# A change to a kernel

A Trainium2 kernel in Tile for eight cores. Each change is traced through the code before it is run; then its result is given, and at the end why.

## The reference

~~~python
import numpy as np
import jax
import jax.numpy as jnp
def _softmax(x, axis=-1):
    return jax.nn.softmax(x, axis=axis)
def _gelu(x):
    return jax.nn.gelu(x, approximate=True)
def _silu(x):
    return jax.nn.silu(x)
def _sigmoid(x):
    return jax.nn.sigmoid(x)
def _layernorm(x, axis=-1, eps=1e-05):
    m = jnp.mean(x, axis=axis, keepdims=True)
    v = jnp.var(x, axis=axis, keepdims=True)
    return (x - m) / jnp.sqrt(v + eps)
def _scatter_add(tgt, idx, src, axis=0):
    return tgt.at[idx].add(src)
def _segment_sum(src, seg, n):
    return jax.ops.segment_sum(src, seg, n)
kernel_name = 'mk_macaron_d1_jaxref_r8_82bf64'
def setup_float32(seed: int=0):
    np.random.seed(seed)
    _w = jnp.asarray
    def _L0_attn_setup():
        import jax, jax.numpy as jnp
        import numpy as np
        GAMMA = 0.96875
        H = 128
        B = 4
        L = 256
        key = jax.random.key(0)
        k0, k1, k2, k3, k4 = jax.random.split(key, 5)
        x = jax.random.normal(k0, (B, L, H), dtype=jnp.float32)
        weight_q = jax.random.normal(k1, (H, H), dtype=jnp.float32) / H
        weight_k = jax.random.normal(k2, (H, H), dtype=jnp.float32) / H
        weight_v = jax.random.normal(k3, (H, H), dtype=jnp.float32) / H
        theta = jax.random.normal(k4, (H,), dtype=jnp.float32) / H
        return {'x': x, 'weight_q': weight_q, 'weight_k': weight_k, 'weight_v': weight_v, 'theta': theta}
    _L0_attn_in = _L0_attn_setup()
    def _L0_ffn_setup():
        import jax, jax.numpy as jnp
        import numpy as np
        B, S, D, H, E, F, K = (2, 128, 128, 16, 8, 512, 2)
        EPS = 1e-05
        def _layernorm(x, g, b):
            mu = jnp.mean(x, axis=-1, keepdims=True)
            var = jnp.mean(jnp.square(x - mu), axis=-1, keepdims=True)
            return (x - mu) * jax.lax.rsqrt(var + EPS) * g + b
        key = jax.random.key(0)
        ks = jax.random.split(key, 12)
        w = lambda k, shape: jax.random.normal(k, shape, dtype=jnp.float32) * 0.02
        return {'x': jax.random.normal(ks[0], (B, S, D), dtype=jnp.float32), 'ln1_g': jnp.ones((D,), jnp.float32), 'ln1_b': jnp.zeros((D,), jnp.float32), 'ln2_g': jnp.ones((D,), jnp.float32), 'ln2_b': jnp.zeros((D,), jnp.float32), 'Wq': w(ks[1], (D, D)), 'Wk': w(ks[2], (D, D)), 'Wv': w(ks[3], (D, D)), 'Wo': w(ks[4], (D, D)), 'Wg': w(ks[5], (D, E)), 'W1': w(ks[6], (E, D, F)), 'b1': jnp.zeros((E, F), jnp.float32), 'W2': w(ks[7], (E, F, D)), 'b2': jnp.zeros((E, D), jnp.float32)}
    _L0_ffn_in = _L0_ffn_setup()
    _d = {'L0_attn_x': _L0_attn_in['x'], 'L0_attn_weight_q': _L0_attn_in['weight_q'], 'L0_attn_weight_k': _L0_attn_in['weight_k'], 'L0_attn_weight_v': _L0_attn_in['weight_v'], 'L0_attn_theta': _L0_attn_in['theta'], 'L0_ffn_ln1_g': _L0_ffn_in['ln1_g'], 'L0_ffn_ln1_b': _L0_ffn_in['ln1_b'], 'L0_ffn_ln2_g': _L0_ffn_in['ln2_g'], 'L0_ffn_ln2_b': _L0_ffn_in['ln2_b'], 'L0_ffn_Wq': _L0_ffn_in['Wq'], 'L0_ffn_Wk': _L0_ffn_in['Wk'], 'L0_ffn_Wv': _L0_ffn_in['Wv'], 'L0_ffn_Wo': _L0_ffn_in['Wo'], 'L0_ffn_Wg': _L0_ffn_in['Wg'], 'L0_ffn_W1': _L0_ffn_in['W1'], 'L0_ffn_b1': _L0_ffn_in['b1'], 'L0_ffn_W2': _L0_ffn_in['W2'], 'L0_ffn_b2': _L0_ffn_in['b2']}
    _x0 = _d['L0_attn_x']
    _d['L0_attn_x'] = jax.random.normal(jax.random.fold_in(jax.random.key(0), 1), (4, 1024, 128), dtype=_x0.dtype)
    del _x0
    return _d
def reference_float32(L0_attn_x, L0_attn_weight_q, L0_attn_weight_k, L0_attn_weight_v, L0_attn_theta, L0_ffn_ln1_g, L0_ffn_ln1_b, L0_ffn_ln2_g, L0_ffn_ln2_b, L0_ffn_Wq, L0_ffn_Wk, L0_ffn_Wv, L0_ffn_Wo, L0_ffn_Wg, L0_ffn_W1, L0_ffn_b1, L0_ffn_W2, L0_ffn_b2):
    def _L0_attn_ref(x, weight_q, weight_k, weight_v, theta):
        import jax, jax.numpy as jnp
        import numpy as np
        GAMMA = 0.96875
        H = 128
        B = 4
        L = 256
        Bb, Ll, Hh = x.shape
        dt = x.dtype
        seq = jnp.arange(1, Ll + 1, dtype=dt)
        zero = jnp.asarray(0.0, dtype=dt)
        thetas = jnp.exp(zero * seq[:, None] * theta[None, :])
        theta_conj = thetas
        q = jnp.matmul(x, weight_q) * thetas[None]
        k = jnp.matmul(x, weight_k) * theta_conj[None]
        v = jnp.matmul(x, weight_v)
        n = jnp.arange(Ll)
        diff = n[:, None] - n[None, :]
        D = jnp.where(diff >= 0, jnp.asarray(GAMMA, dt) ** diff.astype(dt), jnp.zeros((), dt))
        scores = jnp.einsum('bid,bjd->bij', q, k) * D[None]
        return jnp.einsum('bij,bjd->bid', scores, v)
    def _L0_ffn_ref(x, ln1_g, ln1_b, ln2_g, ln2_b, Wq, Wk, Wv, Wo, Wg, W1, b1, W2, b2):
        import jax, jax.numpy as jnp
        import numpy as np
        B, S, D, H, E, F, K = (2, 128, 128, 16, 8, 512, 2)
        EPS = 1e-05
        def _layernorm(x, g, b):
            mu = jnp.mean(x, axis=-1, keepdims=True)
            var = jnp.mean(jnp.square(x - mu), axis=-1, keepdims=True)
            return (x - mu) * jax.lax.rsqrt(var + EPS) * g + b
        Bb, Ss, Dd = x.shape
        Dh = Dd // H
        h = _layernorm(x, ln1_g, ln1_b)
        q = (h @ Wq).reshape(Bb, Ss, H, Dh)
        k = (h @ Wk).reshape(Bb, Ss, H, Dh)
        v = (h @ Wv).reshape(Bb, Ss, H, Dh)
        scores = jnp.einsum('bqhd,bkhd->bhqk', q, k) / jnp.sqrt(jnp.float32(Dh))
        attn = jax.nn.softmax(scores, axis=-1)
        ctx = jnp.einsum('bhqk,bkhd->bqhd', attn, v).reshape(Bb, Ss, Dd)
        x = x + ctx @ Wo
        m = _layernorm(x, ln2_g, ln2_b)
        xt = m.reshape(-1, Dd)
        T = xt.shape[0]
        probs = jax.nn.softmax(xt @ Wg, axis=-1)
        wts, idx = jax.lax.top_k(probs, K)
        wts = wts / jnp.sum(wts, axis=-1, keepdims=True)
        h1 = jax.nn.gelu(jnp.einsum('td,edf->etf', xt, W1) + b1[:, None, :])
        ye = jnp.einsum('etf,efd->etd', h1, W2) + b2[:, None, :]
        sel = ye[idx, jnp.arange(T)[:, None], :]
        moe_out = jnp.sum(wts[..., None] * sel, axis=1).reshape(Bb, Ss, Dd)
        return x + moe_out
    x = L0_attn_x
    x = x + 0.5 * _L0_ffn_ref(_layernorm(x, axis=-1), L0_ffn_ln1_g, L0_ffn_ln1_b, L0_ffn_ln2_g, L0_ffn_ln2_b, L0_ffn_Wq, L0_ffn_Wk, L0_ffn_Wv, L0_ffn_Wo, L0_ffn_Wg, L0_ffn_W1, L0_ffn_b1, L0_ffn_W2, L0_ffn_b2)
    x = x + _L0_attn_ref(_layernorm(x, axis=-1), L0_attn_weight_q, L0_attn_weight_k, L0_attn_weight_v, L0_attn_theta)
    x = x + 0.5 * _L0_ffn_ref(_layernorm(x, axis=-1), L0_ffn_ln1_g, L0_ffn_ln1_b, L0_ffn_ln2_g, L0_ffn_ln2_b, L0_ffn_Wq, L0_ffn_Wk, L0_ffn_Wv, L0_ffn_Wo, L0_ffn_Wg, L0_ffn_W1, L0_ffn_b1, L0_ffn_W2, L0_ffn_b2)
    return x
_drawn_inputs = setup_float32
def setup_float32(seed=0):
    import zlib
    import numpy as np
    out = dict(_drawn_inputs(seed))
    spreads = {'L0_ffn_ln1_g': (1.0, 0.6),
     'L0_ffn_ln1_b': (0.0, 0.8),
     'L0_ffn_ln2_g': (1.0, 0.6),
     'L0_ffn_ln2_b': (0.0, 0.737),
     'L0_ffn_b1': (0.0, 0.799),
     'L0_ffn_b2': (0.0, 0.444)}
    factors = {'L0_ffn_Wq': 8.0, 'L0_ffn_Wk': 8.0, 'L0_ffn_Wv': 8.0, 'L0_ffn_Wo': 8.0, 'L0_ffn_W1': 3.011}
    for name, (base, spread) in spreads.items():
        noise = np.random.default_rng([zlib.crc32(name.encode()), seed]).standard_normal(out[name].shape)
        drawn = base * np.exp(spread * noise) if base else spread * noise
        out[name] = jnp.asarray(drawn.astype(out[name].dtype))
    for name, factor in factors.items():
        out[name] = (out[name] * factor).astype(out[name].dtype)
    return out
def setup_inputs():
    return {k: jnp.asarray(v).astype(jnp.bfloat16) for k, v in setup_float32(0).items()}
def reference(**inputs):
    out = reference_float32(**{k: v.astype(jnp.float32) for k, v in inputs.items()})
    return jax.tree.map(lambda v: v.astype(jnp.bfloat16), out)
~~~

## The kernel

This version passes the check below. Parts that the changes do not touch are left out, as marked.

~~~python
# ... lines 1 to 6 stand in the diff
FR = mybir.dt.float32r
BF = mybir.dt.bfloat16
I32 = mybir.dt.int32
AF = mybir.ActivationFunctionType
ALU = mybir.AluOpType
AX = mybir.AxisListType
ET = mybir.EngineType
PSUM = bass.MemoryType.PSUM
EPS = 1e-5
GAMMA = 0.96875
SHIFT = 40.0
RL_LO, RL_HI = 1e-36, 1e30
NE = 8
def input_shard_spec():
    return {"L0_attn_x": (("core_a", "core_b"), None, None)}
def _consts():
# ... lines 23 to 29 stand in the diff
        dk.append(np.where(diff >= 0, GAMMA ** np.maximum(diff, 0).astype(np.float64), 0.0))
    grow = np.broadcast_to((GAMMA ** (i256 + 1.0))[None, :], (128, 256))
    aug = (p % 32 == 8).astype(np.float64)[:, None]
# ... lines 33 to 45 stand in the diff
    def later(self, delta, fn):
        self.seq += 1
        self.pend.append((self.step + delta, self.seq, fn))
    def chain(self, delta, fns, gap=2):
        def link(k):
            fns[k]()
            if k + 1 < len(fns):
                self.later(gap, lambda: link(k + 1))
        self.later(delta, lambda: link(0))
# ... lines 55 to 65 left out
    def run(self, items):
        n = len(items)
        def front(ix):
            ix = [items[i] for i in ix if i < n]
            for h in range(2):
                for it in ix:
                    it.front(h)
            for it in ix:
                it.act()
        front([0])
        front([1])
        self.due()
        front([2])
        if isinstance(items[0], self.serial):
            for i in range(n):
                front([i + 3])
                items[i].back(0)
                items[i].back(1)
                items[i].end()
                self.step += 1
                self.due()
            return
        for i in range(1, n + 1, 2):
            front([i + 2, i + 3])
            ix = [items[k] for k in (i - 1, i) if k < n]
            for h in range(2):
                for it in ix:
                    it.back(h)
            for it in ix:
                it.end()
            self.step += 2
            self.due()
# ... lines 98 to 107 stand in the diff
    mm = T.matmul
    with contextlib.ExitStack() as st:
# ... lines 110 to 119 stand in the diff
        xin = [cp.tile([128, 2, 128], BF, name=f"xin{c}") for c in range(4)]
# ... lines 121 to 164 stand in the diff
            load_w(nc.sync, n)
        coef = cp.tile([128, 3], F32, name="coef")
        nc.sync.dma_start(out=coef[:], in_=coef_d[bass.ds(own, 1), :, :].rearrange("o p f -> p (o f)"))
# ... lines 168 to 180 stand in the diff
        wgp = cp.tile([128, 8], FR, name="wgp")
        pt_ = cp.tile([128, 128], BF, name="pmat")
        amat = cp.tile([128, 128], BF, name="amat")
        row127 = cp.tile([1, 128], BF, name="row127")
        V.memset(row127[:], 0.0)
        V.memset(row127[:, 127:128], 1.0)
        def stats(x, tag):
            bst = wk.tile([128, 2, 6], F32, tag="bst" + tag, name="bst")
            mv = wk.tile([128, 2, 2], F32, tag="mv" + tag, name="mv")
            for t in range(2):
                V.bn_stats(bst[:, t, :], x[:, t, :])
                V.bn_aggr(mv[:, t, :], bst[:, t, :])
            return mv
        def rstd(mv, tag, forms):
            n = 2 * len(forms)
            vv = wk.tile([128, n], F32, tag="vv" + tag, name="vv")
            r = wk.tile([128, n], F32, tag="r" + tag, name="r")
            for k, (a, b) in enumerate(forms):
                V.tensor_scalar(vv[:, 2 * k:2 * k + 2], mv[:, :, 1], a, b, ALU.mult, ALU.add)
            G.tensor_tensor(r[:], vv[:], mhalf.broadcast_to([128, n]), op=ALU.pow)
            return r
        ONE, TWO = (1.0, EPS), (1.0 + EPS, EPS * EPS)
        def normalize(dst, x, mv, r):
            for t in range(2):
                V.tensor_scalar(dst[:, t, :], x[:, t, :], mv[:, t, 0:1], r[:, t:t + 1], ALU.subtract, ALU.mult)
        def transp(n, fp):
            p = misc([128, 256], n.dtype, "pT")
            for t in range(2):
                T.transpose(p[:, 128 * t:128 * t + 128], n[:, t, :], idf if fp else idb[:])
            return p
        def exchange(src, dst, pat):
            with tc.collective(replica_groups=groups, shared_outs=[dst], sems=1) as cc:
                inc = cc.remote_dma_broadcast_einops(dst, src, remote_sem=cc.sems[0], repeat=pat)
                cc.wait_inc(cc.sems[0], inc, acquire=[dst])
        def proj_kq(g, c, hT):
            p = misc([128, 2, 256], name="pkq")
            mm(p[:, 0, :], wkp[:, g].rearrange("p h c -> p (h c)"), hT, start=True, stop=True)
            mm(p[:, 1, :], wqp[:, g].rearrange("p h c -> p (h c)"), hT, start=True, stop=True)
            V.tensor_scalar(KT[g][c][:], p[:, 0, :], kb, None, ALU.add)
            V.tensor_scalar(QT[g][c][:], p[:, 1, :], 8.0 ** -0.5, qb, ALU.mult, ALU.add)
        def proj_k(g, c, hT):
            p = misc([128, 256], name="pk")
            mm(p[:], wkp[:, g].rearrange("p h c -> p (h c)"), hT, start=True, stop=True)
            V.tensor_scalar(KT[g][c][:], p[:], kb, None, ALU.add)
        def proj_v(c, hT):
            p = misc([128, 2, 128], name="pv_")
            for t in range(2):
                mm(p[:, t, :], hT[:, 128 * t:128 * t + 128], wvr[:], start=(t == 0), stop=True, skip_group_check=True)
            V.tensor_copy(vaug[c][:, :, :, 0:8], p[:].rearrange("p t (h d) -> p t h d", d=8))
        pipe = Pipe()
        pipe.serial = ()
        class FFN:
            def __init__(self, f):
                self.f = f
                t = lambda n, shape, dt, **k: [wk.tile(shape, dt, tag=f"{n}{c}", name=f"{n}{f}{c}", **k) for c in range(2)]
                self.acc = t("acc", [128, 2, 128], F32)
# ... lines 237 to 243 stand in the diff
                self.__dict__.update(locals())
            def front(self, h):
                if h == 0:
                    self.sp = ps.tile([128, 2, 2, 256], F32, tag="S", bufs=3, name="sp")
                for j in range(2):
                    r = 32 * (2 * self.hp + j)
                    mm(self.sp[:, j, h, :], KT[self.g][self.ch][r:r + 9, 128 * h:128 * h + 128], QT[self.g][self.c][r:r + 9, :],
                       start=True, stop=True)
            def act(self):
                self.pt = wk.tile([128, 2, 2, 256], BF, tag="pt", bufs=5, name="pt")
                S.activation(self.pt[:], self.sp[:], AF.Exp)
            def back(self, h):
                F, g = self.F, self.g
                if self.first and h == 0 and self.hp == 0:
                    F.pv = ps.tile([128, 256], F32, tag="pv", name="pv")
                for j in range(2):
                    hd = 2 * self.hp + j
                    mm(F.pv[32 * hd:32 * hd + 32, :], vaug[self.ch][:, h, 4 * g + hd, :], self.pt[:, j, h, :],
                       start=(self.first and h == 0), stop=(self.last and h == 1), skip_group_check=True)
            def end(self):
                if not (self.last and self.hp == 1):
# ... lines 265 to 271 stand in the diff
                    V.tensor_tensor(u[:], F.pv[:], prev[:], op=ALU.add)
# ... lines 273 to 291 stand in the diff
                for g in range(4):
                    for k, ch in enumerate(chs):
                        for hp in range(2):
                            items.append(Att(F, c, g, ch, hp, k == 0, k == len(chs) - 1, fresh, final, safe))
            return items
        class Moe:
            def __init__(self, F, c, e):
                self.__dict__.update(locals())
            def front(self, h):
                if h == 0:
                    self.sp = ps.tile([128, 4, 256], F32, tag="S", bufs=3, name="hp")
                for q in (2 * h, 2 * h + 1):
                    mm(self.sp[:, q, :], w1p[:, self.e, 128 * q:128 * q + 128], self.F.mT[self.c][:], start=True, stop=True)
            def act(self):
                self.h1 = wk.tile([128, 4, 256], BF, tag="h1", bufs=4, name="h1")
                S.activation(self.h1[:], self.sp[:], AF.Gelu_apprx_tanh)
            def back(self, h):
                if h == 0:
                    self.y = ps.tile([128, 2, 128], F32, tag="pv", name="y")
                for q in (2 * h, 2 * h + 1):
                    for t in range(2):
                        mm(self.y[:, t, :], self.h1[:, q, 128 * t:128 * t + 128], w2[:, 4 * self.e + q, :],
                           start=(q == 0 and t == 0), stop=(q == 3), skip_group_check=True)
                if h == 1:
                    acc, w = self.F.acc[self.c], self.F.w[self.c]
                    for t in range(2):
                        V.scalar_tensor_tensor(acc[:, t, :], self.y[:, t, :], w[:, t, self.e:self.e + 1], acc[:, t, :], op0=ALU.mult, op1=ALU.add)
            def end(self):
                pass
        pipe.serial = Moe
        def post(F, c):
            s = {}
            def p1():
                wo = misc([128, 2, 128], name="wo")
                for g in range(4):
                    for t in range(2):
                        mm(wo[:, t, :], F.cx[c][:, g, 128 * t:128 * t + 128], wop[:, g, :],
                           start=(g == 0 and t == 0), stop=(g == 3), skip_group_check=True)
                x2 = s["x2"] = wk.tile([128, 2, 128], F32, tag="x2", name="x2")
# ... lines 331 to 341 stand in the diff
                lp = misc([128, 2, 8], name="lp")
                for t in range(2):
                    mm(lp[:, t, :], F.mT[c][:, 128 * t:128 * t + 128], wgp[:], start=(t == 0), stop=True, skip_group_check=True)
                lg = wk.tile([128, 2, 8], F32, tag="lg", name="lg")
                V.tensor_copy(lg[:], lp[:])
                top = wk.tile([128, 2, 8], F32, tag="top", name="top")
                for t in range(2):
                    V.max(top[:, t, :], lg[:, t, :])
                sm = wk.tile([128, 2], F32, tag="sm", name="sm")
                V.tensor_tensor(sm[:], top[:, :, 0], top[:, :, 1], op=ALU.add)
                z = wk.tile([128, 2, 8], F32, tag="z", name="z")
                msk = wk.tile([128, 2, 8], F32, tag="msk", name="msk")
                for t in range(2):
                    V.tensor_scalar(z[:, t, :], lg[:, t, :], 2.0, sm[:, t:t + 1], ALU.mult, ALU.subtract)
                    V.tensor_scalar(msk[:, t, :], lg[:, t, :], top[:, t, 1:2], 0.25, ALU.is_ge, ALU.mult)
                S.activation(z[:], z[:], AF.Tanh, scale=0.5)
                V.scalar_tensor_tensor(F.w[c][:], z[:], 1.0, msk[:], op0=ALU.add, op1=ALU.mult)
            def p4():
                p = misc([8, 256], name="pw")
                for t in range(2):
                    T.transpose(p[:, 128 * t:128 * t + 128], F.w[c][:, t, :], idf)
                wT = s["wT"] = wk.tile([8, 256], BF, tag="wT", name="wT")
                V.tensor_copy(wT[:], p[:])
            def p5():
                p = misc([128, 2, 128], name="pb")
                for t in range(2):
                    mm(p[:, t, :], s["wT"][:, 128 * t:128 * t + 128], b2[:], start=(t == 0), stop=True, skip_group_check=True)
# ... lines 369 to 383 stand in the diff
                for c in range(2):
                    for g in range(4):
                        for t in range(2):
                            mt = wk.tile([128, 128], F32, tag="mt", name="mt")
                            V.memset(mt[:], 0.0)
                            for hd in range(4):
                                r = 32 * hd
                                sp = ps.tile([128, 2, 2, 256], F32, tag="S", bufs=3, name="spx")
                                for ch in range(4):
                                    mm(sp[:, ch // 2, ch % 2, :], QT[g][c][r:r + 8, 128 * t:128 * t + 128], KT[g][ch][r:r + 8, :],
                                       start=True, stop=True)
                                mx = wk.tile([128, 1], F32, tag="mx", name="mx")
                                V.tensor_reduce(mx[:], sp[:].rearrange("p a b q -> p (a b q)"), axis=AX.X, op=ALU.max)
                                V.tensor_scalar(mt[:, r + 8:r + 9], mx[:], -1.0, SHIFT, ALU.mult, ALU.add)
                            p = misc([128, 128], name="pmt")
                            T.transpose(p[:], mt[:], idf)
                            V.tensor_tensor(QT[g][c][:, 128 * t:128 * t + 128], QT[g][c][:, 128 * t:128 * t + 128], p[:], op=ALU.add)
# ... lines 401 to 444 stand in the diff
            V.tensor_scalar(pt_[:], idb[:], g2, s[:, 0:1], ALU.mult, ALU.add)
            V.tensor_copy(pt_[:, 127:128], bb2)
            p = misc([128, 8], name="pg")
            mm(p[:], pt_[:], wg[:], start=True, stop=True)
            V.tensor_copy(wgp[:], p[:])
        def w_prep(e):
            p = misc([128, 512], name="pw1")
            mm(p[:], pt_[:], w1[:, e, :], start=True, stop=False)
            mm(p[:], row127[:], b1[:, e, :], start=False, stop=True)
            V.tensor_copy(w1p[:, e, :], p[:])
        aT = {}
        def a_prep(n):
            p = misc([128, 128], BF, "pa")
            T.transpose(p[:], wn[n][:], idb[:])
            aT[n] = cp.tile([128, 128], BF, name="t_" + n)
            V.tensor_copy(aT[n][:], p[:])
        def a_prep2():
            p = misc([128, 128], name="pa2")
            mm(p[:], aT["attn_weight_q"][:], aT["attn_weight_k"][:], start=True, stop=True)
            V.tensor_copy(amat[:], p[:])
# ... lines 465 to 471 stand in the diff
        fallback(F0)
        pidv = V.partition_id()
        pa, pb = pidv // 2, 1 - pidv % 2
        def partner(all_):
            return all_[:].rearrange("p (a b) f -> p a b f", b=2)[:, bass.ds(pa, 1), bass.ds(pb, 1), :].rearrange("p a b f -> p (a b f)")
        F1 = FFN(1)
        F1.x = [None, None]
        F1.x1 = [cp.tile([128, 2, 128], F32, name=f"x1b_{c}") for c in range(2)]
        R = [{}, {}]
        def retention(c):
            s = R[c]
            acc = F0.acc[c]
            def r1():
                mv = stats(acc, "r")
                r = rstd(mv, "r", [ONE])
                s["n"] = wk.tile([128, 2, 128], BF, tag="rn", name="rn")
                normalize(s["n"], acc, mv, r)
            def r2():
                p = transp(s["n"], False)
                s["nT"] = wk.tile([128, 256], BF, tag="nT", name="nT")
                V.tensor_copy(s["nT"][:], p[:])
            def r3():
                p = misc([128, 2, 128], name="vps")
                for t in range(2):
                    mm(p[:, t, :], s["nT"][:, 128 * t:128 * t + 128], wn["attn_weight_v"][:], start=(t == 0), stop=True, skip_group_check=True)
                vd = s["vd"] = wk.tile([128, 2, 128], BF, tag="vd", name="vd")
# ... lines 498 to 501 left out
            def r4():
# ... lines 503 to 509 left out
            def r5():
# ... lines 511 to 516 left out
            def r6():
                p = misc([128, 2, 256], name="sps")
                for t in range(2):
                    mm(p[:, t, :], s["nT"][:, 128 * t:128 * t + 128], s["qT"][:], start=True, stop=True)
                s["sd"] = wk.tile([128, 512], BF, tag="sd", name="sd")
                V.tensor_tensor(s["sd"][:], p[:].rearrange("p t q -> p (t q)"), DK, op=ALU.mult)
            def r7():
                s["nr"] = cp.tile([128, 128], BF, name=f"nr{c}")
                V.tensor_copy(s["nr"][:], partner(s["nall"]))
                ss = s["ss"] = wk.tile([128, 128], BF, tag="ss", name="ss")
                if c == 0:
                    V.tensor_scalar(ss[:], s["nr"][:], coef[:, 0:1], None, ALU.mult)
                else:
                    a = wk.tile([128, 128], F32, tag="ssa", name="ssa")
                    V.tensor_scalar(a[:], R[0]["nst"][:], GAMMA ** 256, None, ALU.mult)
                    V.scalar_tensor_tensor(a[:], R[0]["nr"][:], coef[:, 1:2], a[:], op0=ALU.mult, op1=ALU.add)
                    V.scalar_tensor_tensor(ss[:], s["nr"][:], coef[:, 2:3], a[:], op0=ALU.mult, op1=ALU.add)
                p = misc([128, 2, 128], name="rps")
                for tq in range(2):
                    for tk in range(2):
                        mm(p[:, tq, :], s["sd"][:, 256 * tk + 128 * tq:256 * tk + 128 * tq + 128], s["vt"][:, tk, :],
                           start=(tq == 0 and tk == 0), stop=False, skip_group_check=True)
                for tq in range(2):
                    mm(p[:, tq, :], s["qd"][:, 128 * tq:128 * tq + 128], ss[:], start=False, stop=True, skip_group_check=True)
                xB = s["xB"] = cp.tile([128, 2, 128], F32, name=f"xB{c}")
                V.tensor_tensor(xB[:], acc[:], p[:], op=ALU.add)
                F1.x[c] = xB[:]
                mv = stats(xB, "h")
# ... lines 545 to 557 stand in the diff
            for d, f in zip(steps, fns):
# ... lines 559 to 579 stand in the diff
        pipe.run([Moe(F1, 0, e) for e in range(NE)])
        pipe.flush()
        fallback(F1)
        ov = outs[0].rearrange("b (c h p t) d -> c h p b (t d)", c=2, h=2, t=2)
        def output(c):
            yo = cp.tile([128, 256], BF, name=f"yo{c}")
            V.tensor_copy(yo[:], F1.acc[c][:].rearrange("p t d -> p (t d)"))
            yall = cp.tile([128, 8, 256], BF, name=f"yall{c}")
            exchange(yo[:], yall[:], "R p f -> S p R f")
# ... lines 589 to 591 left out
        pipe.run([Moe(F1, 1, e) for e in range(NE)])
        pipe.flush()
        output(1)
~~~

## The check

Each version is built for the chip and then run in the instruction-level simulator with its race detector on. The run must end, and the outputs must be finite and agree with the reference within bounds. A version can fail by a data race, a semaphore race, a deadlock, NaN or inf, wrong values, a read of memory that it has not written, or a refusal by the build. The simulator fills memory that was never written with NaN and refuses most reads of bytes that still belong to an earlier tile. Tile gives a tile its slot at its first write; tiles of one tag take their slots in the order in which the code first writes them, while other ready work may be reordered; a deadlock over slots is found when the kernel is built.

## Change 1, to the kernel above

~~~diff
--- before.py
+++ after.py
@@ -1,6 +1,5 @@
 import contextlib
 import numpy as np
-import ml_dtypes
 import concourse.bass as bass
 from concourse import mybir
 F32 = mybir.dt.float32
@@ -23,7 +22,7 @@
     p = np.arange(128)
     i256 = np.concatenate([2 * p, 2 * p + 1])
     ident = np.eye(128)
-    esel = (p[:, None] == (32 * (p[None, :] // 32) + 8)).astype(np.float64)
+    esel = (p[:, None] == (32 * np.arange(4)[None, :] + 8)).astype(np.float64)
     dk = []
     for tk in range(2):
         diff = i256[None, :] - (2 * p + tk)[:, None]
@@ -33,13 +32,13 @@
     e127 = (p == 127).astype(np.float64)[:, None]
     one = np.ones((128, 1))
     cols = [-SHIFT * aug, aug, e127, 1 - e127, -e127, -0.5 * one, one, 0 * one,
-            GAMMA ** (255.0 - 2 * p)[:, None], GAMMA ** (254.0 - 2 * p)[:, None]]
-    c0 = np.concatenate([ident] + cols, axis=1)
-    c1 = np.concatenate([esel] + dk + [grow], axis=1)
+            GAMMA ** (255.0 - 2 * p)[:, None], GAMMA ** (254.0 - 2 * p)[:, None], EPS * EPS * one]
+    c0 = np.concatenate([ident] + cols + [esel], axis=1)
+    c1 = np.concatenate(dk + [grow], axis=1)
     coef = np.zeros((2, 128, 3))
     coef[0, :] = [0.0, 1.0, 0.0]
     coef[1, :] = [1.0, GAMMA ** 512.0, 1.0]
-    return c0.astype(np.float32), c1.astype(np.float32), ident.astype(ml_dtypes.bfloat16), coef.astype(np.float32)
+    return c0.astype(np.float32), c1.astype(np.float32), coef.astype(np.float32)
 class Pipe:
     def __init__(self):
         self.step, self.seq, self.pend = 0, 0, []
@@ -98,10 +97,9 @@
 def kernel(tc, ins, outs):
     nc = tc.nc
     V, S, G, T = nc.vector, nc.scalar, nc.gpsimd, nc.tensor
-    c0_np, c1_np, idb_np, coef_np = _consts()
+    c0_np, c1_np, coef_np = _consts()
     c0_d = nc.inline_tensor(c0_np, name="c0d")
     c1_d = nc.inline_tensor(c1_np, name="c1d")
-    idb_d = nc.inline_tensor(idb_np, name="idbd")
     coef_d = nc.inline_tensor(coef_np, name="coefd")
     groups = [list(range(8))]
     I = {k[3:]: v for k, v in ins.items()}
@@ -110,10 +108,17 @@
         cp = st.enter_context(tc.tile_pool(name="cp", bufs=1))
         wk = st.enter_context(tc.tile_pool(name="wk", bufs=2))
         ps = st.enter_context(tc.tile_pool(name="ps", bufs=1, space=PSUM))
-        st.enter_context(tc.manual_schedule(engines={ET.PE, ET.Activation}))
+        st.enter_context(tc.manual_schedule(engines={ET.PE, ET.Activation, ET.DVE}))
         def misc(shape, dtype=F32, name="mi"):
             return ps.tile(shape, dtype, tag="misc", name=name)
-        S.preload_act_table_set("exp_and_others")
+        wn = {}
+        def load_w(e, n):
+            wn[n] = cp.tile([128, 128], BF, name="w_" + n)
+            e.dma_start(out=wn[n][:], in_=I[n][:, :])
+        c0 = cp.tile([128, 143], F32, name="c0")
+        nc.scalar.dma_start(out=c0[:], in_=c0_d[:])
+        load_w(nc.scalar, "ffn_Wk")
+        load_w(nc.scalar, "ffn_Wq")
         pid = nc.sync.partition_id()
         own = pid % 2
         oth = 1 - own
@@ -121,44 +126,32 @@
         for c in range(4):
             o = (own, oth)[c // 2]
             nc.sync.dma_start(out=xin[c][:], in_=I["attn_x"][0, bass.ds(o * 256 + 512 * (c % 2), 256), :].rearrange("(p t) d -> p t d", t=2))
-        wn = {}
-        def load_w(e, n):
-            wn[n] = cp.tile([128, 128], BF, name="w_" + n)
-            e.dma_start(out=wn[n][:], in_=I[n][:, :])
-        c0 = cp.tile([128, 138], F32, name="c0")
-        nc.scalar.dma_start(out=c0[:], in_=c0_d[:])
+        load_w(nc.scalar, "ffn_Wv")
+        S.preload_act_table_set("natural_log_exp_and_others")
         vecs = cp.tile([4, 128], BF, name="vecs")
         for i, n in enumerate(("ffn_ln1_g", "ffn_ln1_b", "ffn_ln2_g", "ffn_ln2_b")):
             G.dma_start(out=vecs[i:i + 1, :], in_=I[n][None, :])
-        idb = cp.tile([128, 128], BF, name="idb")
-        nc.scalar.dma_start(out=idb[:], in_=idb_d[:])
-        load_w(nc.scalar, "ffn_Wq")
-        load_w(nc.scalar, "ffn_Wk")
-        load_w(nc.scalar, "ffn_Wv")
-        c1 = cp.tile([128, 896], F32, name="c1")
-        nc.sync.dma_start(out=c1[:], in_=c1_d[:])
         idf = c0[:, 0:128]
         qb, kb, e127, m127, ne127, mhalf, onec, zero = (c0[:, 128 + i:129 + i] for i in range(8))
         gv = [c0[:, 136 + t:137 + t] for t in range(2)]
-        DK = c1[:, 128:640]
-        grow = c1[:, 640:896]
+        eps2c = c0[:, 138:139]
+        w1 = cp.tile([128, NE, 512], BF, name="w1")
+        w2 = cp.tile([128, NE * 4, 128], BF, name="w2")
+        w1v = I["ffn_W1"].rearrange("e d f -> d e f")
+        w2v = I["ffn_W2"].rearrange("e (c f) d -> f (e c) d", f=128)
+        for e in range(0, NE, 2):
+            nc.sync.dma_start(out=w1[:, e:e + 2, :], in_=w1v[:, e:e + 2, :])
+        c1 = cp.tile([128, 768], F32, name="c1")
+        nc.sync.dma_start(out=c1[:], in_=c1_d[:])
+        DK = c1[:, 0:512]
+        grow = c1[:, 512:768]
         wop = cp.tile([128, 4, 128], BF, name="wop")
-        G.memset(wop[:], 0.0)
-        wov = I["ffn_Wo"].rearrange("(g hh d) n -> hh d g n", g=4, hh=4)
-        for hh in range(4):
-            nc.sync.dma_start(out=wop[32 * hh:32 * hh + 8, :, :], in_=wov[hh])
         wg = cp.tile([128, 8], BF, name="wg")
         nc.sync.dma_start(out=wg[:], in_=I["ffn_Wg"][:, :])
         b1 = cp.tile([1, NE, 512], BF, name="b1")
         nc.sync.dma_start(out=b1[:], in_=I["ffn_b1"][None, :, :])
         b2 = cp.tile([8, 128], BF, name="b2")
         nc.sync.dma_start(out=b2[:], in_=I["ffn_b2"][:, :])
-        w1 = cp.tile([128, NE, 512], BF, name="w1")
-        w2 = cp.tile([128, NE * 4, 128], BF, name="w2")
-        w1v = I["ffn_W1"].rearrange("e d f -> d e f")
-        w2v = I["ffn_W2"].rearrange("e (c f) d -> f (e c) d", f=128)
-        for e in range(0, NE, 2):
-            nc.sync.dma_start(out=w1[:, e:e + 2, :], in_=w1v[:, e:e + 2, :])
         for e in range(0, NE, 2):
             nc.sync.dma_start(out=w2[:, 4 * e:4 * e + 8, :], in_=w2v[:, 4 * e:4 * e + 8, :])
         for n in ("attn_weight_q", "attn_weight_k", "attn_weight_v"):
@@ -168,13 +161,21 @@
         wqp = cp.tile([128, 4, 4, 32], FR, name="wqp")
         wkp = cp.tile([128, 4, 4, 32], FR, name="wkp")
         wvr = cp.tile([128, 128], FR, name="wvr")
-        esel = cp.tile([128, 128], FR, name="esel")
+        esel = cp.tile([128, 4], FR, name="esel")
+        idr = cp.tile([128, 128], FR, name="idr")
+        idb = cp.tile([128, 128], BF, name="idb")
+        zb = cp.tile([128, 1], BF, name="zb")
+        V.memset(zb[:], 0.0)
         vecT = cp.tile([128, 4], F32, name="vecT")
         g1, bb1, g2, bb2 = (vecT[:, i:i + 1] for i in range(4))
         vaug = [cp.tile([128, 2, 16, 32], BF, name=f"vaug{c}") for c in range(4)]
         for c in range(4):
             G.memset(vaug[c][:], 0.0)
             G.memset(vaug[c][:, :, :, 8:9], 1.0)
+        G.memset(wop[:], 0.0)
+        wov = I["ffn_Wo"].rearrange("(g hh d) n -> hh d g n", g=4, hh=4)
+        for hh in range(4):
+            nc.sync.dma_start(out=wop[32 * hh:32 * hh + 8, :, :], in_=wov[hh])
         KT = [[cp.tile([128, 256], FR, name=f"KT{g}{c}") for c in range(4)] for g in range(4)]
         QT = [[cp.tile([128, 256], FR, name=f"QT{g}{c}") for c in range(2)] for g in range(4)]
         w1p = cp.tile([128, NE, 512], FR, name="w1p")
@@ -237,7 +238,7 @@
                 self.mT = t("mT", [128, 256], FR, bufs=1)
                 self.w = t("w", [128, 2, 8], F32)
                 self.cx = t("cx", [128, 4, 256], BF, bufs=1)
-                self.rr = wk.tile([128, 16], F32, tag="rr", name=f"rr{f}")
+                self.rr = wk.tile([128, 8, 8], F32, tag="rr", name=f"rr{f}")
                 self.u = {}
         class Att:
             def __init__(self, F, c, g, ch, hp, first, last, fresh, final, safe):
@@ -265,7 +266,7 @@
                     return
                 F, g, c, key = self.F, self.g, self.c, (self.c, self.g)
                 prev = F.u.get(key)
-                u = wk.tile([128, 256], FR if self.final else F32, tag="u" if self.final else f"up{g}", name="u")
+                u = wk.tile([128, 256], FR if self.final else F32, tag="u" if self.final else f"up{g}", bufs=3 if self.final else 2, name="u")
                 if self.fresh:
                     V.tensor_copy(u[:], F.pv[:])
                 else:
@@ -273,19 +274,25 @@
                 F.u[key] = u
                 if not self.final:
                     return
-                def norm():
-                    lb = misc([128, 256], name="lb")
-                    mm(lb[:], esel[:], u[:], start=True, stop=True)
-                    rl = wk.tile([128, 256], F32, tag="rl", name="rl")
-                    V.reciprocal(rl[:], lb[:])
-                    V.tensor_tensor(F.cx[c][:, g, :], u[:], rl[:], op=ALU.mult)
-                    if not self.safe:
-                        k = 4 * c + g
-                        V.tensor_reduce(F.rr[:, k:k + 1], rl[:], axis=AX.X, op=ALU.max)
-                        V.tensor_reduce(F.rr[:, 8 + k:9 + k], rl[:], axis=AX.X, op=ALU.min)
-                pipe.later(2, norm)
+                n = {}
+                def norm1():
+                    lp = misc([128, 2, 4], name="lT")
+                    for t in range(2):
+                        mm(lp[:, t, :], u[:, 128 * t:128 * t + 128], esel[:], start=(t == 0), stop=True, skip_group_check=True)
+                    rT = n["rT"] = wk.tile([128, 2, 4, 32], FR, tag="rT", name="rT")
+                    k = 4 * c + g
+                    rr = F.rr[:, k, :] if not self.safe else wk.tile([128, 8], F32, tag="rrs", name="rrs")[:]
+                    V.reciprocal(rr, lp[:].rearrange("p t h -> p (t h)"))
+                    V.tensor_copy(rT[:].rearrange("p t h d -> p (t h) d"), rr.unsqueeze(2).broadcast_to([128, 8, 32]))
+                def norm2():
+                    rl = misc([128, 2, 128], name="rl")
+                    for t in range(2):
+                        mm(rl[:, t, :], n["rT"][:, t].rearrange("p h d -> p (h d)"), idr[:], start=(t == 0), stop=True, skip_group_check=True)
+                    V.tensor_tensor(F.cx[c][:, g, :], u[:], rl[:].rearrange("p t q -> p (t q)"), op=ALU.mult)
+                pipe.later(2, norm1)
+                pipe.later(4, norm2)
                 if g == 3:
-                    pipe.chain(4, post(F, c))
+                    pipe.chain(6, post(F, c))
         def att_items(F, passes, safe=False):
             items = []
             for c, chs, fresh, final in passes:
@@ -331,11 +338,12 @@
                 V.tensor_tensor(x2[:], F.x1[c][:], wo[:], op=ALU.add)
                 mv = stats(x2, "p")
                 r = rstd(mv, "p", [ONE])
-                n = s["n"] = wk.tile([128, 2, 128], F32, tag="np", name="np")
-                normalize(n, x2, mv, r)
+                s["n"] = wk.tile([128, 2, 128], F32, tag="np", name="np")
+                s["ln"] = (s["n"], x2, mv, r)
                 V.scalar_tensor_tensor(F.acc[c][:].rearrange("p t d -> p (t d)"), x2[:].rearrange("p t d -> p (t d)"), 0.5,
                                        F.x[c].rearrange("p t d -> p (t d)"), op0=ALU.mult, op1=ALU.add)
             def p2():
+                normalize(*s["ln"])
                 p = transp(s["n"], True)
                 V.tensor_scalar(F.mT[c][:], p[:], m127, e127, ALU.mult, ALU.add)
             def p3():
@@ -369,15 +377,16 @@
                 V.tensor_tensor(F.acc[c][:], F.acc[c][:], p[:], op=ALU.add)
             return [p1, p2, p3, p4, p5]
         def check_flag(F):
-            ok = wk.tile([128, 16], F32, tag="ok", name="ok")
-            V.tensor_scalar(ok[:, 0:8], F.rr[:, 0:8], RL_HI, None, ALU.is_le)
-            V.tensor_scalar(ok[:, 8:16], F.rr[:, 8:16], RL_LO, None, ALU.is_ge)
-            p = misc([1, 16], name="okp")
+            ok = wk.tile([128, 128], F32, tag="ok", name="ok")
+            rr = F.rr[:].rearrange("p a b -> p (a b)")
+            V.tensor_scalar(ok[:, 0:64], rr, RL_HI, None, ALU.is_le)
+            V.tensor_scalar(ok[:, 64:128], rr, RL_LO, None, ALU.is_ge)
+            p = misc([1, 128], name="okp")
             mm(p[:], onec, ok[:], start=True, stop=True)
             tot = wk.tile([1, 1], F32, tag="tot", name="tot")
             V.tensor_reduce(tot[:], p[:], axis=AX.X, op=ALU.add)
             F.fl = wk.tile([1, 1], I32, tag="fl", name="fl")
-            V.tensor_scalar(F.fl[:], tot[:], 2047.5, None, ALU.is_lt)
+            V.tensor_scalar(F.fl[:], tot[:], 16383.5, None, ALU.is_lt)
         def fallback(F):
             rv = nc.values_load(F.fl[0:1, 0:1], min_val=0, max_val=1)
             with tc.If(rv > 0):
@@ -401,44 +410,58 @@
                 pipe.run(att_items(F, [(c, (0, 1, 2, 3), True, True) for c in range(2)], safe=True))
                 pipe.flush()
                 pipe.run([Moe(F, 0, e) for e in range(NE)])
-        vp = misc([128, 4], BF, "vp")
-        T.transpose(vp[:], vecs[:], idb[0:4, 0:4])
-        V.tensor_copy(vecT[:], vp[:])
-        for dst, n in ((wkp, "ffn_Wk"), (wqp, "ffn_Wq")):
-            V.tensor_copy(dst[:].rearrange("p g h d -> p (g h d)"), zero.broadcast_to([128, 512]))
-            V.tensor_copy(dst[:, :, :, 0:8], wn[n][:].rearrange("p (g h d) -> p g h d", g=4, h=4))
-        V.tensor_copy(wvr[:], wn["ffn_Wv"][:])
         hT = [cp.tile([128, 256], FR, name=f"hT{c}") for c in range(4)]
         F0 = FFN(0)
         F0.x = [xin[c][:] for c in range(2)]
         F0.x1 = [cp.tile([128, 2, 128], F32, name=f"x1_{c}") for c in range(2)]
-        sx = {}
-        def ln_in(c):
-            mv = stats(xin[c], f"i{c}")
-            r = rstd(mv, f"i{c}", [TWO] + ([ONE] if c < 2 else []))
-            n = sx[c] = wk.tile([128, 2, 128], F32, tag=f"nin{c}", bufs=1, name=f"n{c}")
-            normalize(n, xin[c], mv, r)
-            if c < 2:
-                normalize(F0.x1[c], xin[c], mv, r[:, 2:4])
-        def tr_in(c):
-            p = transp(sx[c], True)
-            V.tensor_scalar(hT[c][:], p[:], g1, bb1, ALU.mult, ALU.add)
-        for c in range(4):
-            ln_in(c)
-        tr_in(0)
-        proj_kq(0, 0, hT[0][:])
-        V.tensor_copy(esel[:], c1[:, 0:128])
+        nin = [cp.tile([128, 2, 128], F32, name=f"nin{c}") for c in range(4)]
+        mvs = [None] * 4
         def lam(f, *a):
             return lambda: f(*a)
-        for d, f in ((0, lam(proj_kq, 1, 0, hT[0][:])), (0, lam(proj_v, 0, hT[0][:])), (0, lam(proj_kq, 2, 0, hT[0][:])),
-                     (2, lam(proj_kq, 3, 0, hT[0][:])), (2, lam(tr_in, 1)), (4, lam(proj_kq, 0, 1, hT[1][:])),
-                     (4, lam(tr_in, 2)), (6, lam(proj_v, 1, hT[1][:])), (6, lam(proj_k, 0, 2, hT[2][:])),
-                     (6, lam(tr_in, 3)), (8, lam(proj_k, 0, 3, hT[3][:])), (8, lam(proj_v, 2, hT[2][:])),
-                     (10, lam(proj_v, 3, hT[3][:]))):
+        def tr_in(c):
+            p = transp(nin[c], True)
+            V.tensor_scalar(hT[c][:], p[:], g1, bb1, ALU.mult, ALU.add)
+        for dst in (wkp, wqp):
+            V.tensor_copy(dst[:].rearrange("p g h d -> p (g h d)"), zb[:].broadcast_to([128, 512]))
+        mvs[0] = stats(xin[0], "i0")
+        ra = cp.tile([128, 2], F32, name="ra")
+        S.activation(ra[:], mvs[0][:, :, 1], AF.Ln, bias=eps2c, scale=1.0 + EPS)
+        S.activation(ra[:], ra[:], AF.Exp, scale=-0.5)
+        S.preload_act_table_set("exp_and_others")
+        for dst, n in ((wkp, "ffn_Wk"), (wqp, "ffn_Wq")):
+            V.tensor_copy(dst[:, :, :, 0:8], wn[n][:].rearrange("p (g h d) -> p g h d", g=4, h=4))
+        V.tensor_copy(idb[:], idf)
+        vp = misc([128, 4], BF, "vp")
+        T.transpose(vp[:], vecs[:], idb[0:4, 0:4])
+        normalize(nin[0], xin[0], mvs[0], ra)
+        V.tensor_copy(vecT[:], vp[:])
+        tr_in(0)
+        V.tensor_copy(wvr[:], wn["ffn_Wv"][:])
+        mvs[1] = stats(xin[1], "i1")
+        rb = [None] * 4
+        rb[1] = rstd(mvs[1], "i1", [TWO])
+        proj_kq(0, 0, hT[0][:])
+        def ln23():
+            for c in (2, 3):
+                mvs[c] = stats(xin[c], f"i{c}")
+                rb[c] = rstd(mvs[c], f"i{c}", [TWO])
+        def norm_in(c):
+            normalize(nin[c], xin[c], mvs[c], rb[c])
+        def x1_a():
+            rb[0] = [rstd(mvs[c], f"x{c}", [ONE]) for c in range(2)]
+            V.tensor_copy(esel[:], c0[:, 139:143])
+            V.tensor_copy(idr[:], idf)
+        def x1_b(c):
+            normalize(F0.x1[c], xin[c], mvs[c], rb[0][c])
+        for d, f in ((0, lam(proj_kq, 1, 0, hT[0][:])), (0, lam(proj_v, 0, hT[0][:])), (0, lam(proj_kq, 2, 0, hT[0][:])), (0, lam(norm_in, 1)),
+                     (2, lam(tr_in, 1)), (2, lam(proj_kq, 3, 0, hT[0][:])), (4, ln23),
+                     (6, lam(proj_v, 1, hT[1][:])), (6, lam(norm_in, 2)), (8, lam(tr_in, 2)), (10, lam(norm_in, 3)), (12, lam(proj_v, 2, hT[2][:])),
+                     (12, x1_a), (14, lam(tr_in, 3)), (20, lam(proj_v, 3, hT[3][:])), (18, lam(x1_b, 0)), (20, lam(x1_b, 1))):
             pipe.later(d, f)
-        for g in (1, 2, 3):
-            for k, f in enumerate((lam(proj_kq, g, 1, hT[1][:]), lam(proj_k, g, 2, hT[2][:]), lam(proj_k, g, 3, hT[3][:]))):
-                pipe.later(4 + 6 * g + 2 * k, f)
+        for g in range(4):
+            pipe.later((4, 4, 6, 8)[g], lam(proj_kq, g, 1, hT[1][:]))
+            pipe.later(10 + 2 * g, lam(proj_k, g, 2, hT[2][:]))
+            pipe.later(18 + 2 * g, lam(proj_k, g, 3, hT[3][:]))
         def w_prep0():
             s = wk.tile([128, 1], F32, tag="ng", name="ng")
             V.tensor_tensor(s[:], g2, ne127, op=ALU.mult)
@@ -465,7 +488,8 @@
         prep = [w_prep0] + [lam(w_prep, e) for e in range(NE)] + [lam(a_prep, "attn_weight_q"), lam(a_prep, "attn_weight_k"), a_prep2]
         for k, f in enumerate(prep):
             pipe.later(38 + 2 * k, f)
-        pipe.run(att_items(F0, [(0, (0,), True, False), (0, (1, 2, 3), False, True), (1, (0, 1, 2, 3), True, True)]))
+        pipe.run(att_items(F0, [(0, (0,), True, False), (0, (1,), False, False), (0, (2,), False, False), (0, (3,), False, True),
+                                (1, (0, 1, 2, 3), True, True)]))
         pipe.later(8, lam(check_flag, F0))
         pipe.run([Moe(F0, 0, e) for e in range(NE)])
         pipe.flush()
@@ -545,13 +569,13 @@
                 r = rstd(mv, "h", [TWO, ONE])
                 s["n2"] = wk.tile([128, 2, 128], F32, tag="n2", name="n2")
                 normalize(s["n2"], xB, mv, r)
-                normalize(F1.x1[c], xB, mv, r[:, 2:4])
+                s["x1"] = (F1.x1[c], xB, mv, r[:, 2:4])
             def r8():
                 p = transp(s["n2"], True)
                 V.tensor_scalar(hT[c][:], p[:], g1, bb1, ALU.mult, ALU.add)
                 s["hall"] = cp.tile([128, 8, 256], FR, name=f"hall{c}")
                 exchange(hT[c][:], s["hall"][:], "R p f -> S p R f")
-            return [r1, r2, r3, r4, r5, r6, r7, r8]
+            return [r1, r2, r3, r4, r5, r6, r7, r8, lambda: normalize(*s["x1"])]
         def partner_h(c):
             V.tensor_copy(hT[2 + c][:], partner(R[c]["hall"]))
         def at(steps, fns):
@@ -559,21 +583,21 @@
                 pipe.later(d, f)
         ret = retention(0)
         ret[0]()
-        at((0, 1, 2, 3, 4, 6, 8), ret[1:])
+        at((0, 1, 2, 3, 4, 6, 8, 8), ret[1:])
         pipe.run([Moe(F0, 1, e) for e in range(NE)])
         pipe.flush()
         ret = retention(1)
         ret[0]()
         proj_kq(0, 0, hT[0][:])
         for d, f in ((0, lam(proj_kq, 1, 0, hT[0][:])), (0, lam(proj_v, 0, hT[0][:])), (0, lam(proj_kq, 2, 0, hT[0][:])),
-                     (2, lam(proj_kq, 3, 0, hT[0][:])), (4, lam(partner_h, 0)), (8, lam(proj_v, 2, hT[2][:])),
-                     (12, lam(proj_v, 1, hT[1][:])), (18, lam(partner_h, 1)), (20, lam(proj_v, 3, hT[3][:]))):
+                     (2, lam(proj_kq, 3, 0, hT[0][:])), (2, lam(partner_h, 0)), (6, lam(proj_v, 2, hT[2][:])),
+                     (14, lam(proj_v, 1, hT[1][:])), (16, lam(partner_h, 1)), (22, lam(proj_v, 3, hT[3][:]))):
             pipe.later(d, f)
-        at((0, 2, 4, 4, 6, 8, 10), ret[1:])
+        at((0, 2, 4, 4, 6, 8, 10, 20), ret[1:])
         for g in range(4):
             pipe.later(4 + 2 * g, lam(proj_k, g, 2, hT[2][:]))
             pipe.later(12 + 2 * g, lam(proj_kq, g, 1, hT[1][:]))
-            pipe.later(20 + 2 * g, lam(proj_k, g, 3, hT[3][:]))
+            pipe.later(18 + 2 * g, lam(proj_k, g, 3, hT[3][:]))
         pipe.run(att_items(F1, [(0, (0,), True, False), (0, (2,), False, False), (0, (1,), False, False), (0, (3,), False, True),
                                 (1, (0, 1, 2, 3), True, True)]))
         pipe.later(8, lam(check_flag, F1))
~~~

### Trace

1. Hunks in order.
- Constants: `ml_dtypes` and `idb_np` go. `esel` becomes [128,4] at the end of `c0`, an `EPS * EPS` column is added, and `c1` loses `esel`.
- `manual_schedule` gains `ET.DVE`.
- Load order changes: `c0`, `ffn_Wk` and `ffn_Wq` come first on the scalar queue, `w1` comes earlier, and the `wop` memset and DMAs come later.
- Table preloads: the natural-log set, then the exp set.
- New tiles: `idr`, `idb` by DVE copy, `zb`, `nin`, `ra`, `rT`.
- `F.rr` is [128,8,8], and tag `u` has 3 slots.
- `norm` splits into `norm1`/`norm2`, and `post` starts at 6.
- `p2` takes over the normalize from `p1`.
- `check_flag` sums 128 columns.
- The prologue and its step tables are rewritten, F0 has four c=0 passes, and retention gains a ninth function.

2. Constant columns. The ident takes 0:128. `cols` holds -SHIFT*aug, aug, e127, 1-e127, -e127, -0.5, one, 0, two GAMMA columns and EPS², which is 11 columns, 128 to 138. `esel` follows at 139:143.
The tile is [128,143], `eps2c = c0[:, 138:139]`, and the copy takes `c0[:, 139:143]`. `c1` is 2×256+256 = 768, with `DK` at 0:512 and `grow` at 512:768. All agree.

3. Is `idb` written before use? `V.tensor_copy(idb[:], idf)` precedes `T.transpose(vp[:], vecs[:], idb[0:4, 0:4])`, and the later users come after that. `zb` is memset before its broadcast into `wkp` and `wqp`. The 0:8 columns are overwritten afterwards, as the padding needs.

4. First rstd on ScalarE. Ln is given scale 1+EPS and bias `eps2c`, so it yields ln((1+EPS)·v+EPS²), which is `TWO`. Exp with scale -0.5 gives the inverse root. The Trainium skill states that one set, `natural_log_exp_and_others`, holds both exp and ln, so the preload fits the two calls.
`ra` is [128,2], and `normalize` reads `r[:, t:t+1]`. The input `mvs[0][:, :, 1]` is also [128,2]. The fit error is tiny beside bf16 output.

5. Does the step table produce each KT before its front? The loop does fronts i+2 and i+3 at step i-1, and 8 items make a chunk.
- Step 0 runs `proj_kq` 1 and 2, `proj_v` 0 and `norm_in(1)`. Item 2 (g1) follows it, and item 4 (g2) is at i=1.
- Step 2 gives hT[1] and g3; item 6 is at i=3.
- Step 4 gives KT[0][1] and KT[1][1]; item 8 is fronted at i=5, after that due.
- KT[2][1] is at 6 for item 12 (step 8), and KT[3][1] at 8 for item 14 (step 10).
- hT[2]: `ln23` at 4, `norm_in(2)` at 6, `tr_in(2)` at 8. KT[0][2] is at 10 for item 16 (step 12), and KT[3][2] at 16 for item 22 (step 18).
- hT[3] is at 14. KT[0][3] is at 18 for item 24 (step 20), and KT[3][3] at 24 for item 30 (step 26).
- `vaug[1..3]` are at 6, 12 and 20; their first backs are at loop steps 8, 16 and 24.
Every read follows its write. The bodies of `due` and `flush` are left out; this rests on `due` taking entries whose step is reached.

6. `norm1`, numerically. `mm(lp[:, t, :], u[:, 128t..], esel[:])` gives lp[q,t,h] = u[32h+8, 128t+q], the softmax denominator. Shapes are [128,128] against [128,4], both FR.
The second t has start=False on columns whose bits the first start cleared. The Trainium skill says a matmul without `first_mm` overwrites where the bit is clear, so both halves are right.
`rT` spreads each reciprocal over 32 columns. `norm2` multiplies by `idr`, giving rl[32h+d, t, q] = 1/l. The final multiply reads SBUF `u` and one PSUM operand, within the VectorE limit. Output columns follow u's (t q) order.

7. Are `esel` and `idr` ready? `x1_a` writes them at step 12. The first final item is 25, whose `end` runs at step 24, so `norm1` runs at 26 and `norm2` at 28.

8. Deadlock with DVE in program order: does any tile's reader come after the first write of the tile that reuses its slot?
- `u`, 3 slots: g0 is created at 24, g1 at 26, g2 at 28, g3 at 30. `norm2` for g0 runs at 28, before g3's write.
- `rT`, 2 slots: g0 is written at 26, g1 at 28, g2 at 30; g0's read at 28 is earlier.
- `up{g}`, 2 slots: the third pass writes after the second pass's add has read the first tile.
- `misc` has one slot. `vp` is read by `vecT` before `tr_in(0)`'s transpose. `lT` and `rl` are consumed inside their own function.
- `x2`, `mvp` and `rp` are held from p1 to p2, and post(c=1) starts about 32 steps later. `mvh` and `rh` are held from r7 to the ninth function, with two retentions and two slots.
- `mvi0` and `mvi1` are held until `x1_b`; no second tile takes those tags.
No printed cycle remains. GpSimd's pow depends on earlier DVE writes and on the load of `c0`, and r3 to r5 are partly left out.

9. Does `post` see all of `cx`? For c=0, g3 ends at step 30, `norm2` runs at 34 and p1 at 36. p3 runs at 40, after `w_prep0` writes `wgp` at 38. `F0.x1` is written at 18 and 20, before p1. For c=1, `end` is at 62, `norm2` at 66 and p1 at 68; the tail runs in `flush`, before `fallback(F0)` and before Moe c=1.

10. `check_flag`. The eight k slots fill all of `F.rr`; the last is at 64, and the check is due at 72. Two tests on 64 columns over 128 partitions make 16384 when all pass, and 16383.5 is just below. In the safe path `rrs` stands in, so no stale read arises.

11. F1 timing. `ret[1:]` now has 8 functions and both `at` tuples have 8 entries.
`partner_h(0)` at 2 follows the exchange of retention 0, and KT[0][2] is at 4 for item 8 (step 4). r8 at 10 precedes `proj_kq(0,1)` at 12, needed by item 16 at step 12. `partner_h(1)` at 16 precedes `proj_k(0,3)` at 18 for item 24 at step 20, and `proj_v(3)` at 22 precedes step 24. `F1.x1[1]` at 20 comes well before post(F1,1).

12. Space. `u` adds 1 KiB, while `rT` (2 KiB) replaces `rl` (2 KiB). `idr` equals the old `esel` and `c1` shrinks. Growth is small. PSUM stays at 6 banks for S, one for pv and one for misc.

13. Weighing. No fault was found. The riskiest new access is the `norm1`/`norm2` path on one misc bank with DVE in fixed order; it is closed by `pipe.later(4, norm2)` running before the third later `u`. Residual doubt lies in the left-out retention lines under fixed DVE order. The forecast is a pass.

Verdict before the run: it passes the check (chance of passing: 82 in 100).

### Result

The version passed the check.

## Why change 1 passed

A near version gave wrong values:

~~~text
AssertionError: relative error 9.439326e-01 > 2e-2
assert 0.9439325778716022 < 0.02
~~~

From that version to this one:

~~~diff
--- before.py
+++ after.py
@@ -147,7 +147,4 @@
         grow = c1[:, 512:768]
         wop = cp.tile([128, 4, 128], BF, name="wop")
-        wov = I["ffn_Wo"].rearrange("(g hh d) n -> hh d g n", g=4, hh=4)
-        for hh in range(4):
-            nc.sync.dma_start(out=wop[32 * hh:32 * hh + 8, :, :], in_=wov[hh])
         wg = cp.tile([128, 8], BF, name="wg")
         nc.sync.dma_start(out=wg[:], in_=I["ffn_Wg"][:, :])
@@ -177,4 +174,7 @@
             G.memset(vaug[c][:, :, :, 8:9], 1.0)
         G.memset(wop[:], 0.0)
+        wov = I["ffn_Wo"].rearrange("(g hh d) n -> hh d g n", g=4, hh=4)
+        for hh in range(4):
+            nc.sync.dma_start(out=wop[32 * hh:32 * hh + 8, :, :], in_=wov[hh])
         KT = [[cp.tile([128, 256], FR, name=f"KT{g}{c}") for c in range(4)] for g in range(4)]
         QT = [[cp.tile([128, 256], FR, name=f"QT{g}{c}") for c in range(2)] for g in range(4)]
~~~

The change moves both halves of the `wop` fill: `G.memset(wop[:], 0.0)` and the four `nc.sync.dma_start(out=wop[32 * hh:32 * hh + 8, :, :], in_=wov[hh])`. They overlap on rows 32·hh to 32·hh+7, so whichever comes later decides what those rows hold. In this version the memset still stands before the loads, as it did in the kernel before the change. Tile orders overlapping writes to one tile as the code lists them, so the weights land last and zeros remain only in the padding rows.

The near version differs only in the place of those loads: they stand above the memset. There the memset comes second and clears the whole tile, weights included. Every `wop` byte is then zero, the sum in `wo` is zero, and `x2` reduces to `F.x1[c]`: the attention branch vanishes in both FFN calls. All values stay finite and every access is ordered, so no race or NaN is reported. Only the comparison sees it, with "relative error 9.439326e-01 > 2e-2". The message does not name the tile; since the two versions differ in nothing else, the cause is pinned by the diff.

The rule comes from the code: a full clear must precede the partial fill. A chip run of either is not run.

The trace in hindsight. The forecast was right, but the trace left the place shown fragile unchecked. Step 1 notes only "the `wop` memset and DMAs come later", and no later step asks which of the two writes last. The space, slot and step-table checks of steps 5 to 12 rest on printed counts that recount correctly: `norm2` for g0 at 28, 128·128 = 16384, eight functions for eight steps. 

Step 5 rested on a guess about the left-out `due`, and steps 8 and 13 left r3 to r5 open under fixed DVE order. The pass shows those lines did no harm in the simulator. Step 13 ranks the `norm1`/`norm2` path as riskiest; the near run shows `wop` was easier to break.

To carry over. When a change moves a whole-tile memset or the partial loads into that tile, check that the memset still comes first in the code; the wrong order is race-free, finite and wrong.
